# A change to a kernel

A Trainium2 kernel in Tile for eight cores. Each change is traced through the code before it is run; then its result is given, and at the end why.

## The reference

~~~python
import numpy as np
import jax
import jax.numpy as jnp
def _softmax(x, axis=-1):
    return jax.nn.softmax(x, axis=axis)
def _gelu(x):
    return jax.nn.gelu(x, approximate=True)
def _silu(x):
    return jax.nn.silu(x)
def _sigmoid(x):
    return jax.nn.sigmoid(x)
def _layernorm(x, axis=-1, eps=1e-05):
    m = jnp.mean(x, axis=axis, keepdims=True)
    v = jnp.var(x, axis=axis, keepdims=True)
    return (x - m) / jnp.sqrt(v + eps)
def _scatter_add(tgt, idx, src, axis=0):
    return tgt.at[idx].add(src)
def _segment_sum(src, seg, n):
    return jax.ops.segment_sum(src, seg, n)
kernel_name = 'mk_prb_d1_jaxref_r8_d8fdde'
def setup_float32(seed: int=0):
    np.random.seed(seed)
    _w = jnp.asarray
    def _L0_attn_setup():
        import jax, jax.numpy as jnp
        import numpy as np
        FEATS = 128
        HEAD = 16
        HEAD_DIM = FEATS // HEAD
        EPS = 1e-12
        def _l2norm(t):
            n = jnp.sqrt(jnp.sum(t * t, axis=-1, keepdims=True))
            return t / jnp.maximum(n, EPS)
        key = jax.random.key(0)
        ks = jax.random.split(key, 10)
        s = 0.02
        inp = {'x': jax.random.normal(ks[0], (4, 256, FEATS), dtype=jnp.float32), 'Wq': jax.random.normal(ks[1], (FEATS, FEATS), dtype=jnp.float32) * s, 'bq': jnp.zeros((FEATS,), dtype=jnp.float32), 'Wk': jax.random.normal(ks[2], (FEATS, FEATS), dtype=jnp.float32) * s, 'bk': jnp.zeros((FEATS,), dtype=jnp.float32), 'Wv': jax.random.normal(ks[3], (FEATS, FEATS), dtype=jnp.float32) * s, 'bv': jnp.zeros((FEATS,), dtype=jnp.float32), 'Wo': jax.random.normal(ks[4], (FEATS, FEATS), dtype=jnp.float32) * s, 'bo': jnp.zeros((FEATS,), dtype=jnp.float32), 'm': jnp.full((HEAD,), 0.5, dtype=jnp.float32)}
        return inp
    _L0_attn_in = _L0_attn_setup()
    def _L0_ffn_setup():
        import jax, jax.numpy as jnp
        import numpy as np
        D_MODEL = 128
        HIDDEN = 512
        N_EXPERTS = 8
        TOP_K = 2
        key = jax.random.key(0)
        k_x, k_r, k_w1, k_w2 = jax.random.split(key, 4)
        x = jax.random.normal(k_x, (2, 128, D_MODEL), dtype=jnp.float32)
        Wr = jax.random.normal(k_r, (D_MODEL, N_EXPERTS), dtype=jnp.float32) * 0.02
        W1 = jax.random.normal(k_w1, (N_EXPERTS, D_MODEL, HIDDEN), dtype=jnp.float32) * 0.02
        W2 = jax.random.normal(k_w2, (N_EXPERTS, HIDDEN, D_MODEL), dtype=jnp.float32) * 0.02
        return {'x': x, 'Wr': Wr, 'W1': W1, 'W2': W2}
    _L0_ffn_in = _L0_ffn_setup()
    _d = {'L0_attn_x': _L0_attn_in['x'], 'L0_attn_Wq': _L0_attn_in['Wq'], 'L0_attn_bq': _L0_attn_in['bq'], 'L0_attn_Wk': _L0_attn_in['Wk'], 'L0_attn_bk': _L0_attn_in['bk'], 'L0_attn_Wv': _L0_attn_in['Wv'], 'L0_attn_bv': _L0_attn_in['bv'], 'L0_attn_Wo': _L0_attn_in['Wo'], 'L0_attn_bo': _L0_attn_in['bo'], 'L0_attn_m': _L0_attn_in['m'], 'L0_ffn_Wr': _L0_ffn_in['Wr'], 'L0_ffn_W1': _L0_ffn_in['W1'], 'L0_ffn_W2': _L0_ffn_in['W2']}
    _x0 = _d['L0_attn_x']
    _d['L0_attn_x'] = jax.random.normal(jax.random.fold_in(jax.random.key(0), 1), (32, 256, 128), dtype=_x0.dtype)
    del _x0
    return _d
def reference_float32(L0_attn_x, L0_attn_Wq, L0_attn_bq, L0_attn_Wk, L0_attn_bk, L0_attn_Wv, L0_attn_bv, L0_attn_Wo, L0_attn_bo, L0_attn_m, L0_ffn_Wr, L0_ffn_W1, L0_ffn_W2):
    def _L0_attn_ref(x, Wq, bq, Wk, bk, Wv, bv, Wo, bo, m):
        import jax, jax.numpy as jnp
        import numpy as np
        FEATS = 128
        HEAD = 16
        HEAD_DIM = FEATS // HEAD
        EPS = 1e-12
        def _l2norm(t):
            n = jnp.sqrt(jnp.sum(t * t, axis=-1, keepdims=True))
            return t / jnp.maximum(n, EPS)
        b, n, f = x.shape
        def proj(W, bias):
            y = x @ W + bias
            return y.reshape(b, n, HEAD, HEAD_DIM).transpose(0, 2, 1, 3)
        q = _l2norm(proj(Wq, bq))
        k = _l2norm(proj(Wk, bk))
        v = proj(Wv, bv)
        sim = jnp.einsum('bhid,bhjd->bhij', q, k)
        sigma_m = jax.nn.sigmoid(m).reshape(1, HEAD, 1, 1)
        scaling = jnp.asarray(n, dtype=x.dtype) ** sigma_m
        attn = sim / scaling
        out = jnp.einsum('bhij,bhjd->bhid', attn, v)
        out = out.transpose(0, 2, 1, 3).reshape(b, n, f)
        return out @ Wo + bo
    def _L0_ffn_ref(x, Wr, W1, W2):
        import jax, jax.numpy as jnp
        import numpy as np
        D_MODEL = 128
        HIDDEN = 512
        N_EXPERTS = 8
        TOP_K = 2
        B, S, D = x.shape
        flat = x.reshape(-1, D)
        logits = flat @ Wr
        top_vals, top_idx = jax.lax.top_k(logits, TOP_K)
        weights = jax.nn.softmax(top_vals, axis=-1)
        top1 = top_idx[:, 0]
        w_top1 = weights[:, 0]
        h = jax.nn.gelu(jnp.einsum('td,edh->teh', flat, W1), approximate=False)
        y = jnp.einsum('teh,ehd->ted', h, W2)
        y_sel = jnp.take_along_axis(y, top1[:, None, None], axis=1)[:, 0, :]
        out = (w_top1[:, None] * y_sel).reshape(B, S, D)
        return out
    x = L0_attn_x
    xn = _layernorm(x, axis=-1)
    x = x + _L0_attn_ref(xn, L0_attn_Wq, L0_attn_bq, L0_attn_Wk, L0_attn_bk, L0_attn_Wv, L0_attn_bv, L0_attn_Wo, L0_attn_bo, L0_attn_m) + _L0_ffn_ref(xn, L0_ffn_Wr, L0_ffn_W1, L0_ffn_W2)
    return x
_drawn_inputs = setup_float32
def setup_float32(seed=0):
    import zlib
    import numpy as np
    out = dict(_drawn_inputs(seed))
    spreads = {'L0_attn_bq': (0.0, 0.642),
     'L0_attn_bk': (0.0, 0.312),
     'L0_attn_bv': (0.0, 0.311),
     'L0_attn_bo': (0.0, 0.1),
     'L0_attn_m': (0.5, 0.6)}
    factors = {'L0_attn_Wk': 3.613, 'L0_attn_Wv': 3.775}
    for name, (base, spread) in spreads.items():
        noise = np.random.default_rng([zlib.crc32(name.encode()), seed]).standard_normal(out[name].shape)
        drawn = base * np.exp(spread * noise) if base else spread * noise
        out[name] = jnp.asarray(drawn.astype(out[name].dtype))
    for name, factor in factors.items():
        out[name] = (out[name] * factor).astype(out[name].dtype)
    return out
def setup_inputs():
    return {k: jnp.asarray(v).astype(jnp.bfloat16) for k, v in setup_float32(0).items()}
def reference(**inputs):
    out = reference_float32(**{k: v.astype(jnp.float32) for k, v in inputs.items()})
    return jax.tree.map(lambda v: v.astype(jnp.bfloat16), out)
~~~

## The kernel

This version passes the check below. Parts that the changes do not touch are left out, as marked.

~~~python
import math
from contextlib import ExitStack
import concourse.bass as bass
import concourse.tile as tile
from concourse import mybir
from concourse.libnrt import (
    PhysicalAddress,
    get_dma_mask_from_physical,
    logical_to_physical_core_id,
)
BF = mybir.dt.bfloat16
F16 = mybir.dt.float16
# ... lines 13 to 17 left out
ENG = mybir.EngineType
NB = 4
W = 64
SP = 256
# ... lines 22 to 41 stand in the diff
            for d in o[2]:
                users[d].append(i)
        prio = [0.0] * n
# ... lines 45 to 50 stand in the diff
        while left:
            cand = []
            for i in left:
                name, eng, deps, fn, alloc, boost = ops[i]
                if any(fin[d] is None for d in deps):
                    continue
                slot = 0.0
                if alloc and len(held[alloc]) >= self.bufs[alloc]:
                    rel = users[held[alloc][-self.bufs[alloc]]]
                    if any(fin[u] is None for u in rel):
                        continue
                    slot = max(fin[u] for u in rel) + 200
                best = None
# ... lines 64 to 71 stand in the diff
                    if best is None or key < best[3]:
                        best = (st + c, st, e, key)
                cand.append((best[1], -prio[i], i, best))
            t0 = min(c[0] for c in cand)
            st, _, i, best = min((c for c in cand if c[0] <= t0 + 60), key=lambda c: c[1])
            fin[i], on[i] = best[0], best[2]
            free[best[2]] = best[0]
            past[best[2]] = best[1] >= T_IF
            if ops[i][4]:
                held[ops[i][4]].append(i)
# ... lines 82 to 97 stand in the diff
def f32ps(n):
    return {"act": 51 + 0.833 * n, "dve": 66 + 1.04 * n}
def kernel(tc, ins, outs):
    nc = tc.nc
    out = outs[0]
    x = ins["L0_attn_x"]
    pe, dve, act, pool = nc.tensor, nc.vector, nc.scalar, nc.gpsimd
    engs = {"pe": pe, "dve": dve, "act": act, "pool": pool}
    def copy(e, o, i):
        if e == "act":
            act.copy(out=o, in_=i)
        else:
            engs[e].tensor_copy(out=o, in_=i)
    with ExitStack() as st:
        cst = st.enter_context(tc.tile_pool(name="cst", bufs=1))
        bufs = {"a": 2, "h": 2, "x": 2, "o": 1, "r": 1}
        pp_ = {t: st.enter_context(tc.tile_pool(name="ps" + t, bufs=b, space=bass.MemoryType.PSUM))
               for t, b in bufs.items()}
        def ps(tag, shape, dt, name):
            return pp_[tag].tile(shape, dt, name=name, tag=tag)
        def ct(shape, dt, name):
            return cst.tile(shape, dt, name=name)
# ... lines 120 to 131 stand in the diff
        nc.sync.dma_start(out=xsv[:, 0:2], in_=xv[:, 0:2])
        nc.scalar.dma_start(out=wr[:], in_=ins["L0_ffn_Wr"][:, :])
        nc.sync.dma_start(out=xsv[:, 2:4], in_=xv[:, 2:4])
        for i, n in enumerate(("q", "k", "v")):
            nc.sync.dma_start(out=wqkv[:, i * 128:(i + 1) * 128], in_=ins["L0_attn_W" + n][:, :])
        w1v = ins["L0_ffn_W1"][:, :, :].rearrange("e d h -> d e h")
        w2v = ins["L0_ffn_W2"][:, :, :].rearrange("e (p c) d -> p e c d", c=4)
        cc = st.enter_context(tc.collective(replica_groups=[list(range(8))], shared_outs=[g[:] for g in G], sems=NB))
        with tc.manual_schedule():
            ones = ct([128, 128], BF, "ones")
            dve.memset(ones[:], 1.0)
            warm = ps("o", [128, 128], F32, "warm")
            def spin(n):
# ... lines 145 to 158 stand in the diff
            scr = ct([128, 1], F32, "scr")
            act.activation(out=scr[:], in_=one1[:], func=ACT.Gelu)
            ident = ct([128, 128], BF, "ident")
            pool.affine_select(out=ident[:], in_=ones[:], compare_op=ALU.is_equal, fill=0.0,
# ... lines 163 to 166 left out
            pool.iota(ebase[:], pattern=[[0, 4], [-SP, 8]], base=7 * SP, channel_multiplier=0,
                      allow_small_or_imprecise_dtypes=True)
            ltri = ct([128, 128], BF, "ltri")
            pool.affine_select(out=ltri[:], in_=ones[:], compare_op=ALU.is_gt, fill=0.0,
                               base=0, pattern=[[1, 128]], channel_multiplier=-1)
            sel0 = ct([128, 128], BF, "sel0")
            dve.memset(sel0[:], 0.0)
            dve.memset(sel0[0:1, :], 1.0)
# ... lines 175 to 181 stand in the diff
            bmask = ct([128, 16, 8], BF, "bmask")
            kc = ct([128, 4], F32, "kc")
            for i, v in enumerate((math.e, 1.0 / 256, -0.5, -1.0)):
                dve.memset(kc[:, i:i + 1], v)
            wrh = ct([128, 8], BF, "wrh")
            wrl = ct([128, 8], BF, "wrl")
            xT = ct([128, 8, 128], BF, "xT")
# ... lines 189 to 195 stand in the diff
            pp = ct([128, 8], F32, "pp")
            pp16 = ct([128, 8], F16, "pp16")
            gd = ct([128, 8], F32, "gd")
# ... lines 199 to 205 stand in the diff
            gts = ct([128, NB, 4], F32, "gts")
            ppb = ct([128, 8, 128], F16, "ppb")
            hs = ct([128, NB, 4, 2, 4, W], BF, "hs")
            ys = ct([128, NB, 4, 128], BF, "ys")
            yu = ct([128, NB, 4, 128], BF, "yu")
            xnT = ct([128, 8, 128], BF, "xnT")
            qkv = ct([128, 8, 384], BF, "qkv")
            sq = ct([128, 8, 256], BF, "sq")
# ... lines 214 to 219 stand in the diff
            qT = ct([128, 8, 128], BF, "qT")
            em = ct([128, 3], F32, "em")
# ... lines 222 to 233 stand in the diff
                          allow_small_or_imprecise_dtypes=True)
                pool.iota(slot[64:128, :], pattern=[[2 * SP, 4]], base=SP, channel_multiplier=1,
                          allow_small_or_imprecise_dtypes=True)
                pool.tensor_copy(out=ident16[:], in_=ident[:])
            add("c1", {"pool": 400}, ["x0"], f, boost=3000)
            def f(e):
                pool.affine_select(out=bm1[:], in_=ones[:].rearrange("p (h k) -> p h k", h=16),
                                   compare_op=ALU.is_ge, fill=0.0, base=0,
                                   pattern=[[-8, 16], [0, 8]], channel_multiplier=1)
                pool.affine_select(out=bmask[:], in_=bm1[:], compare_op=ALU.is_ge, fill=0.0, base=7,
                                   pattern=[[8, 16], [0, 8]], channel_multiplier=-1)
            add("c2", {"pool": 800}, ["c1"], f, boost=2000)
            def f(e):
                pool.tensor_scalar(out=em[:, 0:1], in0=mh[:], scalar1=-1.0, scalar2=80.0, op0=ALU.mult, op1=ALU.min)
                pool.tensor_tensor(out=em[:, 1:2], in0=kc[:, 0:1], in1=em[:, 0:1], op=ALU.pow)
                pool.tensor_scalar(out=em[:, 2:3], in0=em[:, 1:2], scalar1=1.0, scalar2=None, op0=ALU.add)
                pool.tensor_tensor(out=em[:, 2:3], in0=em[:, 2:3], in1=kc[:, 3:4], op=ALU.pow)
                pool.tensor_tensor(out=em[:, 0:1], in0=kc[:, 1:2], in1=em[:, 2:3], op=ALU.pow)
            add("isc", {"pool": 2200}, ["m", "c2"], f, boost=1000)
            add("msc", {"dve": 196}, ["isc"], lambda e: dve.tensor_scalar(
                out=msc[:], in0=bmask[:].rearrange("p h k -> p (h k)"), scalar1=em[:, 0:1], scalar2=None, op0=ALU.mult))
            def f(e):
                t_["rp"] = ps("x", [128, 8], F32, "rp")
                pe.matmul(t_["rp"][:], lhsT=cen[:], rhs=wr[:], start=True, stop=True)
            add("rp", pec(8), ["wr"], f, "x")
            def f(e):
# ... lines 260 to 270 stand in the diff
                    for i in range(4):
                        pe.transpose(p[:, i, :], xs[:, 4 * h + i, :], ident[:])
                add(f"T{h}", pec(512, 4), [f"x{h}"], f, "a")
                add(f"xTc{h}", {"act": 478, "dve": 331}, [f"T{h}"],
                    lambda e, h=h: copy(e, xT[:, hs_(h), :], t_["xT", h][:]))
                for t in range(4 * h, 4 * h + 4):
                    add(f"bn{t}", {"dve": 202}, [f"x{h}"], lambda e, t=t: dve.bn_stats(out=stt[:, t, :], in_=xs[:, t, :]))
                def f(e, h=h):
                    for t in range(4 * h, 4 * h + 4):
                        dve.bn_aggr(out=mv[:, t, :], in_=stt[:, t, :])
                add(f"bna{h}", {"dve": 300}, [f"bn{t}" for t in range(4 * h, 4 * h + 4)], f)
                def f(e, h=h):
                    pool.tensor_scalar(out=rstd[:, hs_(h)], in0=mv[:, hs_(h), 1], scalar1=LN_EPS, scalar2=None, op0=ALU.add)
# ... lines 284 to 292 stand in the diff
                        t = 4 * h + i
                        pe.matmul(lg[:, i, :], lhsT=xT[:, t, :], rhs=wrh[:], start=True, stop=False)
                        pe.matmul(lg[:, i, :], lhsT=xT[:, t, :], rhs=wrl[:], start=False, stop=True)
                add(f"lg{h}", {"pe": 200}, [f"xTc{h}", "wrhl"], f, "rx"[h])
                def f(e, h=h):
                    for i in range(4):
                        dve.max(out=top[:, 4 * h + i, :], in_=t_["lg", h][:, i, :])
                add(f"mx{h}", {"dve": 300}, [f"lg{h}"], f)
                add(f"oh{h}", {"dve": 102}, [f"mx{h}", f"lg{h}"], lambda e, h=h: dve.tensor_tensor(
                    out=oh[:, hs_(h), :], in0=t_["lg", h][:], in1=top[:, hs_(h), 0:1].to_broadcast([128, 4, 8]),
                    op=ALU.is_equal))
                def f(e, h=h):
                    rk = t_["rk", h] = ps("hh"[h], [128, 2, 2, 8], F32, "rk")
                    oh4 = oh[:, hs_(h), :].rearrange("p (b j) e -> p b j e", j=2)
                    pe.matmul(rk[:], lhsT=sel0[:], rhs=ebase[:], start=True, stop=False)
                    pe.matmul(rk[:], lhsT=ltri[:], rhs=oh[:, hs_(h), :], start=False, stop=False)
                    pe.matmul(rk[:, :, 1, :], lhsT=ones[:], rhs=oh4[:, :, 0, :], start=False, stop=True)
                add(f"rk{h}", {"pe": 90}, [f"oh{h}"], f, "hh"[h])
                add(f"pt{h}", {"dve": 102}, [f"rk{h}"], lambda e, h=h: dve.tensor_tensor(
                    out=pt[:, hs_(h), :], in0=t_["rk", h][:].rearrange("p b j e -> p (b j) e"),
                    in1=oh[:, hs_(h), :], op=ALU.mult))
                add(f"pp{h}", {"dve": 102}, [f"pt{h}"], lambda e, h=h: dve.tensor_reduce(
                    out=pp[:, hs_(h)], in_=pt[:, hs_(h), :], axis=AX.X, op=ALU.max))
                if h == 1:
                    def f(e):
                        cn = t_["cn"] = ps("r", [128, 4, 8], F32, "cn")
                        oh4 = oh[:].rearrange("p (b j) e -> p b j e", j=2)
                        for j in range(2):
                            pe.matmul(cn[:], lhsT=ones[:], rhs=oh4[:, :, j, :], start=(j == 0), stop=(j == 1))
                    add("cn", {"pe": 60}, ["oh0", "oh1"], f, "r")
                    add("cmax", {"dve": 102}, ["cn"], lambda e: dve.tensor_reduce(
# ... lines 324 to 337 stand in the diff
            add("gd", {"dve": 250}, ["mx0", "mx1", "rstd0", "rstd1"], f)
            add("th", {"act": 100}, ["gd"], lambda e: act.activation(out=gd[:], in_=gd[:], func=ACT.Tanh, scale=0.5))
            add("gtb", {"dve": 73}, ["th"], lambda e: dve.tensor_scalar(
                out=gtb[:], in0=gd[:], scalar1=0.5, scalar2=0.5, op0=ALU.mult, op1=ALU.add))
            for b in range(NB):
                h = b // 2
                for j in range(2):
                    t = 2 * b + j
                    add(f"s{t}", {"dve": 263}, [f"pp{h}"], lambda e, t=t: dve.tensor_scalar(
                        out=s_t[:, t, :], in0=iotas[:].rearrange("p e w -> p (e w)"),
                        scalar1=pp[:, t:t + 1], scalar2=None, op0=ALU.is_equal))
                def f(e, b=b):
                    xg = t_["xg", b] = ps("x", [128, 512], F32, "xg")
                    for j in range(2):
                        pe.matmul(xg[:], lhsT=xn[:, 2 * b + j, :], rhs=s_t[:, 2 * b + j, :], start=(j == 0), stop=(j == 1))
                add(f"xg{b}", pec(1024, 2), [f"{n}{2 * b + j}" for n in ("s", "xn") for j in range(2)], f, "x")
                add(f"xgc{b}", f32ps(512), [f"xg{b}"], lambda e, b=b: copy(e, xgs[:, b, :], t_["xg", b][:]))
                def f(e, b=b):
                    gp = t_["gp", b] = ps("r", [128, 4], F32, "gp")
                    for c in range(4):
                        for j in range(2):
                            pe.matmul(gp[:, c:c + 1], lhsT=s_t[:, 2 * b + j, c * 128:(c + 1) * 128],
                                      rhs=gtb[:, 2 * b + j:2 * b + j + 1], start=(j == 0), stop=(j == 1))
                add(f"gp{b}", {"pe": 200}, ["gtb", f"s{2 * b}", f"s{2 * b + 1}"], f, "r")
                add(f"gpc{b}", {"dve": 70, "act": 60}, [f"gp{b}"], lambda e, b=b: copy(e, gts[:, b, :], t_["gp", b][:]))
            for h in range(2):
                def f(e, h=h):
                    pb = t_["pb", h] = ps("a", [128, 4, 128], F32, "pb")
                    for i in range(4):
                        t = 4 * h + i
                        pe.matmul(pb[:, i, :], lhsT=pp16[:, t:t + 1].to_broadcast([128, 128]), rhs=ident16[:],
                                  start=True, stop=True)
                add(f"pb{h}", pec(512, 4), [f"pc{h}", "c1"], f, "a")
                add(f"pbc{h}", f32ps(512), [f"pb{h}"], lambda e, h=h: copy(e, ppb[:, hs_(h), :], t_["pb", h][:]))
            for h in range(2):
                for c in range(4):
                    add(f"sT{h}{c}", {"dve": 263}, [f"pbc{h}", "c1"], lambda e, h=h, c=c: dve.tensor_scalar(
                        out=sT[:, h, c, :], in0=ppb[:, hs_(h), :].rearrange("p j t -> p (j t)"),
                        scalar1=slot[:, c:c + 1], scalar2=None, op0=ALU.is_equal))
            for h in range(2):
                def f(e, h=h):
# ... lines 379 to 386 stand in the diff
                    def f(e, t=t, by_act=by_act):
# ... lines 388 to 399 stand in the diff
                            act.activation(out=sq[:, t, :], in_=qkv[:, t, 0:256], func=ACT.Square)
                        else:
                            engs[e].tensor_tensor(out=sq[:, t, :], in0=qkv[:, t, 0:256], in1=qkv[:, t, 0:256], op=ALU.mult)
# ... lines 403 to 409 stand in the diff
                        out=t.bitcast(I32), in0=s.bitcast(I32), scalar1=1, scalar2=None, op0=ALU.logical_shift_right)),
# ... lines 411 to 423 stand in the diff
                    last = [f"nw{h}_{k}"]
                for b in (2 * h, 2 * h + 1):
                    for t in (2 * b, 2 * b + 1):
                        add(f"qkn{t}", {"pool": 569, "dve": 335}, last, lambda e, t=t: engs[e].tensor_tensor(
                            out=qkn[:, t, :].rearrange("p (g k) -> p g k", k=8),
                            in0=qkv[:, t, 0:256].rearrange("p (g k) -> p g k", k=8),
                            in1=ny[:, t, :].unsqueeze(2).to_broadcast([128, 32, 8]), op=ALU.mult))
                    def f(e, b=b):
                        vk = t_["vk", b] = ps("a", [128, 128], F32, "vk")
                        for j in range(2):
                            pe.matmul(vk[:], lhsT=qkv[:, 2 * b + j, 256:384], rhs=qkn[:, 2 * b + j, 128:256],
                                      start=(j == 0), stop=(j == 1))
# ... lines 436 to 438 left out
                    def f(e, b=b):
                        p = t_["qT", b] = ps("a", [128, 2, 128], BF, "qT_ps")
                        for j in range(2):
                            pe.transpose(p[:, j, :], qkn[:, 2 * b + j, 0:128], ident[:])
# ... lines 443 to 445 left out
                    def f(e, b=b):
                        m = t_["mb", b] = ps("a", [128, 128], F32, "mb_ps")
                        pe.matmul(m[:], lhsT=vkm[:, b, :], rhs=wo[:], start=True, stop=True)
                    add(f"mb{b}", pec(128, 1), [f"vkm{b}", "wo"], f, "a")
                    add(f"mbc{b}", f32ps(128), [f"mb{b}"], lambda e, b=b: copy(e, mb[:, b, :], t_["mb", b][:]))
            w1c = w1[:].rearrange("d e (p c) -> d e c p", c=4)
            for b in range(NB):
                for e2 in range(4):
                    def f(e, b=b, e2=e2):
                        hps = t_["h", b, e2] = ps("h", [128, 2, 4, W], F32, "hps")
                        for i in range(2):
                            g = 2 * e2 + i
                            for c in range(4):
                                pe.matmul(hps[:, i, c, :], lhsT=w1c[:, 7 - g, c, :], rhs=xgs[:, b, g * W:(g + 1) * W],
                                          start=True, stop=True)
# ... lines 461 to 490 stand in the diff
                        pe.matmul(rt[:, j, :], lhsT=qT[:, 2 * b + j, :], rhs=mb[:, b, :], start=(j == 0), stop=False)
# ... lines 492 to 497 left out
                add(f"ra{b}", pec(256), [f"qTc{b}", f"mbc{b}"], fa, "o")
                if b in POOL_GATED:
                    add(f"rt{b}", pec(1024), [f"ra{b}", f"ysc{b}"] + sts,
                        lambda e, b=b: [ff(e, b, j, range(4)) for j in range(2)])
                    add(f"o{b}", {"dve": 335}, [f"ra{b}", f"rt{b}", f"xb{b}"], lambda e, b=b: dve.tensor_tensor(
                        out=o_sb[b][:], in0=t_["rt", b][:], in1=xb[:, 2 * b:2 * b + 2, :], op=ALU.add),
                        boost=(3 - b) * 2500)
                else:
                    add(f"rt{b}", pec(512), [f"ra{b}", f"ysc{b}0"] + sts,
                        lambda e, b=b: [ff(e, b, j, range(2)) for j in range(2)])
                    for j in range(2):
# ... lines 509 to 518 stand in the diff
                    sk = ct([128, 2, 512], BF, "sk")
                    skT = ct([128, 4, 256], BF, "skT")
                    hk = ct([128, 4, 2, 4, W], BF, "hk")
                    xgk = ct([128, 512], BF, "xgk")
                    yk = ct([128, 4, 128], BF, "yk")
# ... lines 524 to 530 stand in the diff
                    with tc.For_i(0, 7):
                        dve.tensor_scalar(out=pk[:], in0=pk[:], scalar1=-32.0, scalar2=None, op0=ALU.add)
# ... lines 533 to 539 stand in the diff
                            p = ps("o", [128, 512], F32, "k_xg")
                            for j in range(2):
                                pe.matmul(p[:], lhsT=xk[:, j, :], rhs=sk[:, j, :], start=(j == 0), stop=(j == 1))
                            act.copy(out=xgk[:], in_=p[:])
                            for e2 in range(4):
                                p = ps("o", [128, 2, 4, W], F32, "k_h")
                                for i in range(2):
                                    g = 2 * e2 + i
# ... lines 548 to 550 left out
                                act.activation(out=hk[:, e2], in_=p[:], func=ACT.Gelu)
                            p = ps("o", [128, 4, 128], F32, "k_y")
                            for e2 in range(4):
                                for c in range(4):
                                    for i in range(2):
                                        pe.matmul(p[64 * i:64 * i + 64, e2, :], lhsT=hk[:, e2, i, c, :],
                                                  rhs=w2[:, 7 - 2 * e2 - i, c, :], start=(c == 0), stop=(c == 3))
                            act.copy(out=yk[:], in_=p[:])
                            p = ps("o", [128, 4, 256], BF, "k_sT")
# ... lines 560 to 562 left out
                            act.copy(out=skT[:], in_=p[:])
                            p = ps("o", [128, 2, 128], F32, "k_o")
                            for j in range(2):
                                for c in range(4):
                                    pe.matmul(p[:, j, :], lhsT=skT[:, c, j * 128:(j + 1) * 128], rhs=yk[:, c, :],
# ... lines 568 to 575 stand in the diff
            rank = arm.logical % 8
            root = logical_to_physical_core_id(arm.logical - rank)
# ... lines 578 to 592 left out
~~~

## The check

Each version is built for the chip and then run in the instruction-level simulator with its race detector on. The run must end, and the outputs must be finite and agree with the reference within bounds. A version can fail by a data race, a semaphore race, a deadlock, NaN or inf, wrong values, a read of memory that it has not written, or a refusal by the build. The simulator fills memory that was never written with NaN and refuses most reads of bytes that still belong to an earlier tile. Tile gives a tile its slot at its first write; tiles of one tag take their slots in the order in which the code first writes them, while other ready work may be reordered; a deadlock over slots is found when the kernel is built.

## Change 1, to the kernel above

~~~diff
--- before.py
+++ after.py
@@ -22,20 +22,22 @@
 LN_EPS = 1e-5
 L2_EPS = 1e-12
 PE_RATE = 1.93
-T_IF = 11000
+T_IF = 9600
+BIAS = {}
 FILL_END = 9500
 POOL_GATED = (0, 1, 2)
 LOAD = {"dve": 1.5, "act": 1.3, "pool": 0.8}
 def input_shard_spec():
     return {"L0_attn_x": (("core_a", "core_b", "hbm"), None, None)}
 class Order:
-    def __init__(self, bufs):
+    def __init__(self, bufs, bias=(), pre=(), post=()):
+        self.bias, self.pre, self.post = dict(bias), pre, post
         self.ops, self.idx, self.bufs = [], {}, bufs
     def add(self, name, eng, deps, fn, alloc=None, boost=0):
         eng = dict(eng)
         self.idx[name] = len(self.ops)
         self.ops.append((name, eng, [self.idx[d] for d in deps], fn, alloc, boost))
-    def emit(self, fill, branch):
+    def emit(self, fill, load, branch):
         ops, n = self.ops, len(self.ops)
         users = [[] for _ in range(n)]
         for i, o in enumerate(ops):
@@ -45,6 +47,7 @@
         for i in reversed(range(n)):
             down = max((prio[u] + 200 for u in users[i]), default=0.0)
             prio[i] = max(down, ops[i][5]) + min(ops[i][1].values())
+        prio = [p + self.bias.get(o[0], 0) for p, o in zip(prio, ops)]
         fin, on, free = [None] * n, [None] * n, {}
         held = {t: [] for t in self.bufs}
         order, left, past = [], set(range(n)), {}
@@ -64,8 +67,10 @@
                 for e, c in eng.items():
                     st = max([free.get(e, 0.0), slot] + [fin[d] + (120 if on[d] == e else 220) * (e != "pe" or on[d] != e)
                                                           for d in deps])
+                    if name.startswith(self.post):
+                        st = max(st, T_IF)
                     if st >= T_IF and not past.get(e):
-                        st = max(st, max(free.get(e, 0.0), T_IF) + 600)
+                        st = max(st, max(free.get(e, 0.0), T_IF) + 500)
                     if e == "pe" and st < 5000:
                         c *= 1.6
                     key = st + c * LOAD.get(e, 1.0)
@@ -82,16 +87,20 @@
             order.append((st, len(order), i))
             left.remove(i)
         last = None
+        self.fin = {o[0]: f for o, f in zip(ops, fin)}
         for st, _, i in sorted(order):
+            if load is not None and st >= self.fin["cmax"] + 300 and not on[i].startswith("dma"):
+                load()
+                load = None
             if branch is not None and st >= T_IF and not on[i].startswith("dma"):
                 branch()
                 branch = None
+            assert branch is not None or not ops[i][0].startswith(self.pre), ops[i][0]
             if on[i] == "pe":
                 if last is not None and st < FILL_END:
                     fill(int((st - last) * 0.9 / 107))
                 last = fin[i]
             ops[i][3](on[i])
-        self.span = max(fin)
         self.log = [(st, ops[i][0], on[i], fin[i]) for st, _, i in sorted(order)]
 def pec(cols, n=1):
     return {"pe": cols / PE_RATE}
@@ -120,12 +129,13 @@
         xs = ct([128, 8, 128], BF, "xs")
         xv = x[:, :, :].rearrange("b (p j) d -> p b (j d)", j=2)
         xsv = xs[:].rearrange("p (b j) d -> p b (j d)", j=2)
+        xr = ct([128, 8, 128], BF, "xr")
         wr = ct([128, 8], BF, "wr")
         wqkv = ct([128, 384], BF, "wqkv")
         wo = ct([128, 128], BF, "wo")
         w1 = ct([128, 8, 512], BF, "w1")
         w2 = ct([128, 8, 4, 128], BF, "w2")
-        brow = ct([128, 512], BF, "brow")
+        bb = ct([128, 512], BF, "bb")
         mh = ct([128, 1], BF, "mh")
         G = [ct([128, 8, 256], BF, f"G{b}") for b in range(NB)]
         o_sb = [ct([128, 2, 128], BF, f"o{b}") for b in range(NB)]
@@ -145,14 +155,14 @@
                 for _ in range(n):
                     pe.matmul(warm[:], lhsT=ones[:], rhs=ones[:], start=True, stop=True)
             spin(18)
-            dve.memset(brow[:], 0.0)
             for i, n in enumerate(("q", "k", "v", "o")):
-                nc.sync.dma_start(out=brow[0:1, i * 128:(i + 1) * 128], in_=ins["L0_attn_b" + n][:].unsqueeze(0))
+                nc.sync.dma_start(out=bb[:, i * 128:(i + 1) * 128], in_=ins["L0_attn_b" + n][:].unsqueeze(0).to_broadcast([128, 128]))
             for h in (3, 2, 1, 0):
                 nc.sync.dma_start(out=w1[:, 2 * h:2 * h + 2], in_=w1v[:, 2 * h:2 * h + 2])
             nc.sync.dma_start(out=mh[:], in_=ins["L0_attn_m"][:].unsqueeze(1).unsqueeze(2).to_broadcast([16, 8, 1]))
             for h in (1, 0):
                 nc.sync.dma_start(out=w2[:, 4 * h:4 * h + 4], in_=w2v[:, 4 * h:4 * h + 4])
+            nc.sync.dma_start(out=xr[:].rearrange("p (b j) d -> p b (j d)", j=2), in_=xv[:])
             nc.sync.dma_start(out=wo[:], in_=ins["L0_attn_Wo"][:, :])
             one1 = ct([128, 1], F32, "one1")
             dve.memset(one1[:], 1.0)
@@ -175,7 +185,7 @@
             iotas = ct([128, 8, W], F16, "iotas")
             pool.iota(iotas[:], pattern=[[SP, 8], [1, W]], base=0, channel_multiplier=0,
                       allow_small_or_imprecise_dtypes=True)
-            dve.memset(iotas[:, :, 32:64], -1.0)
+            dve.memset(iotas[:, :, 32:64], -1000.5)
             slot = ct([128, 4], F32, "slot")
             ident16 = ct([128, 128], F16, "ident16")
             bm1 = ct([128, 16, 8], BF, "bm1")
@@ -189,7 +199,6 @@
             stt = ct([128, 8, 6], F32, "stt")
             mv = ct([128, 8, 2], F32, "mv")
             rstd = ct([128, 8], F32, "rstd")
-            nmr = ct([128, 8], F32, "nmr")
             top = ct([128, 8, 8], F32, "top")
             oh = ct([128, 8, 8], BF, "oh")
             pt = ct([128, 8, 8], F32, "pt")
@@ -199,7 +208,6 @@
             gtb = ct([128, 8], BF, "gtb")
             xn = ct([128, 8, 128], BF, "xn")
             xb = ct([128, 8, 128], F32, "xb")
-            bb = ct([128, 512], BF, "bb")
             s_t = ct([128, 8, 512], BF, "s_t")
             sT = ct([128, 2, 4, 512], BF, "sT")
             xgs = ct([128, NB, 512], BF, "xgs")
@@ -214,6 +222,7 @@
             ss = ct([128, 8, 32], F32, "ss")
             ny = ct([128, 8, 32], F32, "ny")
             nt = ct([128, 8, 32], F32, "nt")
+            nu = ct([128, 8, 32], F32, "nu")
             qkn = ct([128, 8, 256], BF, "qkn")
             vkm = ct([128, 4, 128], BF, "vkm")
             mb = ct([128, 4, 128], BF, "mb")
@@ -222,12 +231,12 @@
             msc = ct([128, 128], F32, "msc")
             cmax = ct([128, 1], I32, "cmax")
             t_ = {}
-            S = Order(bufs)
+            S = Order(bufs, BIAS, ("pp", "mx", "bna", "cmax"), ("xb",))
             add = S.add
             hs_ = lambda h: slice(4 * h, 4 * h + 4)
-            for n, t in (("x0", 2400), ("x1", 2980), ("wr", 2400), ("wqkv", 4300), ("b", 5500), ("m", 7500),
+            for n, t in (("x0", 2400), ("x1", 2980), ("wr", 2400), ("wqkv", 4300), ("b", 5500), ("m", 9300),
                          ("w1_0", 6500), ("w1_1", 7200), ("w1_2", 8000), ("w1_3", 8800),
-                         ("w2", 11500), ("wo", 11800)):
+                         ("w2", 12300), ("xr", 13100), ("wo", 13300)):
                 add(n, {"dma_" + n: t}, [], lambda e: None)
             def f(e):
                 pool.iota(slot[0:64, :], pattern=[[2 * SP, 4]], base=0, channel_multiplier=1,
@@ -260,11 +269,6 @@
                 dve.tensor_copy(out=wrh[:], in_=t_["rp"][:])
                 dve.tensor_tensor(out=wrl[:], in0=t_["rp"][:], in1=wrh[:], op=ALU.subtract)
             add("wrhl", {"dve": 260}, ["rp"], f)
-            def f(e):
-                t_["bb"] = ps("a", [128, 512], F32, "bb_ps")
-                pe.matmul(t_["bb"][:], lhsT=sel0[:], rhs=brow[:], start=True, stop=True)
-            add("bbp", pec(512), ["b"], f, "a")
-            add("bb", f32ps(512), ["bbp"], lambda e: copy(e, bb[:], t_["bb"][:]))
             for h in range(2):
                 def f(e, h=h):
                     p = t_["xT", h] = ps("a", [128, 4, 128], BF, "xT_ps")
@@ -284,9 +288,6 @@
                     pool.tensor_tensor(out=rstd[:, hs_(h)], in0=rstd[:, hs_(h)], in1=kc[:, 2:3].to_broadcast([128, 4]),
                                        op=ALU.pow)
                 add(f"rstd{h}", {"pool": 1280}, [f"bna{h}"], f)
-                add(f"nmr{h}", {"dve": 73}, [f"rstd{h}"], lambda e, h=h: dve.scalar_tensor_tensor(
-                    out=nmr[:, hs_(h)], in0=mv[:, hs_(h), 0], scalar=-1.0, in1=rstd[:, hs_(h)],
-                    op0=ALU.mult, op1=ALU.mult))
                 def f(e, h=h):
                     lg = t_["lg", h] = ps("rx"[h], [128, 4, 8], F32, "lg")
                     for i in range(4):
@@ -324,14 +325,9 @@
                         out=cmax[:], in_=t_["cn"][:], axis=AX.XY, op=ALU.max), boost=30000)
                 add(f"pc{h}", {"pool": 130, "dve": 73}, [f"pp{h}"], lambda e, h=h: copy(e, pp16[:, hs_(h)], pp[:, hs_(h)]))
                 for t in range(4 * h, 4 * h + 4):
-                    def f(e, t=t):
-                        if e == "act":
-                            act.activation(out=xn[:, t, :], in_=xs[:, t, :], func=ACT.Identity,
-                                           scale=rstd[:, t:t + 1], bias=nmr[:, t:t + 1])
-                        else:
-                            engs[e].tensor_scalar(out=xn[:, t, :], in0=xs[:, t, :], scalar1=rstd[:, t:t + 1],
-                                              scalar2=nmr[:, t:t + 1], op0=ALU.mult, op1=ALU.add)
-                    add(f"xn{t}", {"dve": 223, "act": 387, "pool": 421}, [f"nmr{h}"], f)
+                    add(f"xn{t}", {"dve": 223, "pool": 421}, [f"rstd{h}"], lambda e, t=t: engs[e].tensor_scalar(
+                        out=xn[:, t, :], in0=xs[:, t, :], scalar1=mv[:, t, 0:1], scalar2=rstd[:, t:t + 1],
+                        op0=ALU.subtract, op1=ALU.mult))
             def f(e):
                 dve.tensor_tensor(out=gd[:], in0=top[:, :, 0], in1=top[:, :, 1], op=ALU.subtract)
                 dve.tensor_tensor(out=gd[:], in0=gd[:], in1=rstd[:], op=ALU.mult)
@@ -379,8 +375,8 @@
                     p = t_["xnT", h] = ps("a", [128, 4, 128], BF, "xnT_ps")
                     for i in range(4):
                         pe.transpose(p[:, i, :], xn[:, 4 * h + i, :], ident[:])
-                add(f"xnT{h}", pec(512, 4), [f"xn{t}" for t in range(4 * h, 4 * h + 4)], f, "a")
-                add(f"xnTc{h}", {"dve": 331, "act": 478}, [f"xnT{h}"],
+                add(f"nT{h}", pec(512, 4), [f"xn{t}" for t in range(4 * h, 4 * h + 4)], f, "a")
+                add(f"nTc{h}", {"dve": 331, "act": 478}, [f"nT{h}"],
                     lambda e, h=h: copy(e, xnT[:, hs_(h), :], t_["xnT", h][:]))
                 for t in range(4 * h, 4 * h + 4):
                     by_act = t % 4 != 3
@@ -388,12 +384,12 @@
                         qp = t_["qp", t] = ps("a", [128, 384], F32, "qp")
                         pe.matmul(qp[:], lhsT=xnT[:, t, :], rhs=wqkv[:], start=True, stop=not by_act)
                         if by_act:
-                            pe.matmul(qp[:], lhsT=sel0[:], rhs=brow[:, 0:384], start=False, stop=True)
-                    add(f"qp{t}", pec(768 if by_act else 384, 1), [f"xnTc{h}", "wqkv", "b", "bb"], f, "a")
+                            pe.matmul(qp[:], lhsT=sel0[:], rhs=bb[:, 0:384], start=False, stop=True)
+                    add(f"qp{t}", pec(768 if by_act else 384, 1), [f"nTc{h}", "wqkv", "b"], f, "a")
                     if by_act:
                         add(f"qkv{t}", {"act": 371}, [f"qp{t}"], lambda e, t=t: act.copy(out=qkv[:, t, :], in_=t_["qp", t][:]))
                     else:
-                        add(f"qkv{t}", {"dve": 470}, [f"qp{t}", "bb"], lambda e, t=t: dve.tensor_tensor(
+                        add(f"qkv{t}", {"dve": 470}, [f"qp{t}", "b"], lambda e, t=t: dve.tensor_tensor(
                             out=qkv[:, t, :], in0=t_["qp", t][:], in1=bb[:, 0:384], op=ALU.add))
                     def f(e, t=t):
                         if e == "act":
@@ -403,7 +399,7 @@
                     add(f"sq{t}", {"pool": 625, "act": 306}, [f"qkv{t}"], f)
                     add(f"ss{t}", {"dve": 335}, [f"sq{t}"], lambda e, t=t: dve.tensor_reduce(
                         out=ss[:, t, :], in_=sq[:, t, :].rearrange("p (g k) -> p g k", k=8), axis=AX.X, op=ALU.add))
-                s_, y_, n_ = (v[:, hs_(h), :] for v in (ss, ny, nt))
+                s_, y_, n_, u_ = (v[:, hs_(h), :] for v in (ss, ny, nt, nu))
                 newton = [
                     ({"dve": 135}, lambda e, s=s_: dve.tensor_scalar_max(s, s, L2_EPS * L2_EPS)),
                     ({"dve": 135}, lambda e, s=s_, t=n_: dve.tensor_scalar(
@@ -411,13 +407,15 @@
                     ({"dve": 135}, lambda e, y=y_, t=n_: dve.tensor_scalar(
                         out=y.bitcast(I32), in0=t.bitcast(I32), scalar1=-1.0, scalar2=float(0x5F3759DF),
                         op0=ALU.mult, op1=ALU.add))]
-                for _ in range(2):
-                    newton += [
-                        ({"dve": 202, "pool": 411}, lambda e, y=y_, t=n_: engs[e].tensor_tensor(out=t, in0=y, in1=y, op=ALU.mult)),
-                        ({"dve": 202}, lambda e, s=s_, t=n_: dve.scalar_tensor_tensor(
-                            out=t, in0=t, scalar=-0.5, in1=s, op0=ALU.mult, op1=ALU.mult)),
-                        ({"dve": 202}, lambda e, y=y_, t=n_: dve.scalar_tensor_tensor(
-                            out=y, in0=t, scalar=1.5, in1=y, op0=ALU.add, op1=ALU.mult))]
+                tt = {"dve": 202, "pool": 411}
+                newton += [
+                    (tt, lambda e, s=s_, y=y_, t=n_: engs[e].tensor_tensor(out=t, in0=y, in1=s, op=ALU.mult)),
+                    (tt, lambda e, y=y_, t=n_: engs[e].tensor_tensor(out=t, in0=t, in1=y, op=ALU.mult)),
+                    ({"dve": 135}, lambda e, u=u_, t=n_: dve.tensor_scalar(
+                        out=u, in0=t, scalar1=0.375, scalar2=-1.25, op0=ALU.mult, op1=ALU.add)),
+                    (tt, lambda e, u=u_, t=n_: engs[e].tensor_tensor(out=u, in0=u, in1=t, op=ALU.mult)),
+                    ({"dve": 202}, lambda e, y=y_, u=u_: dve.scalar_tensor_tensor(
+                        out=y, in0=u, scalar=1.875, in1=y, op0=ALU.add, op1=ALU.mult))]
                 last = [f"ss{t}" for t in range(4 * h, 4 * h + 4)]
                 for k, (c, fn) in enumerate(newton):
                     add(f"nw{h}_{k}", c, last, fn)
@@ -461,30 +459,32 @@
                     add(f"f1{b}{e2}", pec(512, 8), [f"xgc{b}", f"w1_{e2}"], f, "h")
                     add(f"ge{b}{e2}", {"act": 478}, [f"f1{b}{e2}"], lambda e, b=b, e2=e2: act.activation(
                         out=hs[:, b, e2], in_=t_["h", b, e2][:], func=ACT.Gelu))
-                for e2 in range(4):
-                    def f(e, b=b, e2=e2):
-                        if e2 == 0:
+                parts = [range(4)] if b in POOL_GATED else [range(0, 2), range(2, 4)]
+                for k, es in enumerate(parts):
+                    def f(e, b=b, k=k, es=es):
+                        if k == 0:
                             t_["y", b] = ps("x", [128, 4, 128], F32, "yp")
-                        for c in range(4):
-                            for i in range(2):
-                                pe.matmul(t_["y", b][64 * i:64 * i + 64, e2, :], lhsT=hs[:, b, e2, i, c, :],
-                                          rhs=w2[:, 7 - 2 * e2 - i, c, :], start=(c == 0), stop=(c == 3))
-                    add(f"f2{b}{e2}", {"pe": 291}, [f"ge{b}{e2}", "w2"] + ([f"f2{b}{e2 - 1}"] if e2 else []), f,
-                        "x" if e2 == 0 else None)
+                        for e2 in es:
+                            for c in range(4):
+                                for i in range(2):
+                                    pe.matmul(t_["y", b][64 * i:64 * i + 64, e2, :], lhsT=hs[:, b, e2, i, c, :],
+                                              rhs=w2[:, 7 - 2 * e2 - i, c, :], start=(c == 0), stop=(c == 3))
+                    add(f"f2{b}{k}", {"pe": 291 * len(es) + 109}, [f"ge{b}{e2}" for e2 in es] + ["w2"] + [f"f2{b}0"] * k, f,
+                        "x" if k == 0 else None)
                 if b in POOL_GATED:
-                    add(f"yc{b}", {"act": 478}, [f"f2{b}{e2}" for e2 in range(4)], lambda e, b=b: copy(e, yu[:, b], t_["y", b][:]))
+                    add(f"yc{b}", {"act": 478}, [f"f2{b}0"], lambda e, b=b: copy(e, yu[:, b], t_["y", b][:]))
                     add(f"ysc{b}", {"pool": 1150}, [f"yc{b}", f"gpc{b}"], lambda e, b=b: pool.tensor_tensor(
                         out=ys[:, b], in0=yu[:, b], in1=gts[:, b, :].unsqueeze(2).to_broadcast([128, 4, 128]), op=ALU.mult))
                 else:
                     for k in range(2):
                         v = slice(2 * k, 2 * k + 2)
-                        add(f"ysc{b}{k}", {"dve": 335}, [f"f2{b}{2 * k + 1}", f"f2{b}{2 * k}", f"f2{b}0", f"gpc{b}"],
+                        add(f"ysc{b}{k}", {"dve": 335}, [f"f2{b}{k}", f"f2{b}0", f"gpc{b}"],
                             lambda e, b=b, v=v: dve.tensor_tensor(
                                 out=ys[:, b, v], in0=t_["y", b][:, v, :],
                                 in1=gts[:, b, v].unsqueeze(2).to_broadcast([128, 2, 128]), op=ALU.mult))
-                add(f"xb{b}", {"pool": 600}, ["bb"], lambda e, b=b: pool.tensor_tensor(
-                    out=xb[:, 2 * b:2 * b + 2, :], in0=xs[:, 2 * b:2 * b + 2, :],
-                    in1=bb[:, 384:512].unsqueeze(1).to_broadcast([128, 2, 128]), op=ALU.add), boost=30000)
+                add(f"xb{b}", {"pool": 600}, ["b", "xr"], lambda e, b=b: pool.tensor_tensor(
+                    out=xb[:, 2 * b:2 * b + 2, :], in0=xr[:, 2 * b:2 * b + 2, :],
+                    in1=bb[:, 384:512].unsqueeze(1).to_broadcast([128, 2, 128]), op=ALU.add))
                 def fa(e, b=b):
                     rt = t_["rt", b] = ps("o", [128, 2, 128], F32, "rt")
                     for j in range(2):
@@ -509,10 +509,11 @@
                         add(f"rt{b}{j}", pec(256), [f"rt{b}", f"ysc{b}1"], lambda e, b=b, j=j: ff(e, b, j, range(2, 4)))
                         add(f"o{b}{j}", {"dve": 202}, [f"ra{b}", f"rt{b}{j}", f"xb{b}"], lambda e, b=b, j=j: dve.tensor_tensor(
                             out=o_sb[b][:, j, :], in0=t_["rt", b][:, j, :], in1=xb[:, 2 * b + j, :], op=ALU.add))
+            def load():
+                t_["n"] = nc.values_load(cmax[0:1, 0:1], engines=(ENG.PE, ENG.DVE, ENG.Activation, ENG.Pool, ENG.SP),
+                                         min_val=0, max_val=SP)
             def overflow():
-                n = nc.values_load(cmax[0:1, 0:1], engines=(ENG.PE, ENG.DVE, ENG.Activation, ENG.Pool, ENG.SP),
-                                   min_val=0, max_val=256)
-                with tc.If(n > 320, preferred_fallthrough_block=False):
+                with tc.If(t_["n"] > 32, preferred_fallthrough_block=False):
                     pk = ct([128, 8], F32, "pk")
                     gk = ct([128, 8], F32, "gk")
                     xk = ct([128, 2, 128], BF, "xk")
@@ -524,7 +525,14 @@
                     ok = ct([128, 2, 128], F32, "ok")
                     gc = ct([128, 2], F32, "gc")
                     dve.tensor_tensor(out=gk[:], in0=top[:, :, 0], in1=top[:, :, 1], op=ALU.subtract)
-                    dve.tensor_tensor(out=gk[:], in0=gk[:], in1=rstd[:], op=ALU.mult)
+                    rk_ = ct([128, 8], F32, "rk_")
+                    pool.tensor_scalar(out=rk_[:], in0=mv[:, :, 1], scalar1=LN_EPS, scalar2=None, op0=ALU.add)
+                    pool.tensor_tensor(out=rk_[:], in0=rk_[:], in1=kc[:, 2:3].to_broadcast([128, 8]), op=ALU.pow)
+                    xa = ct([128, 8, 128], BF, "xa")
+                    for t in range(8):
+                        dve.tensor_scalar(out=xa[:, t, :], in0=xs[:, t, :], scalar1=mv[:, t, 0:1],
+                                          scalar2=rk_[:, t:t + 1], op0=ALU.subtract, op1=ALU.mult)
+                    dve.tensor_tensor(out=gk[:], in0=gk[:], in1=rk_[:], op=ALU.mult)
                     act.activation(out=gk[:], in_=gk[:], func=ACT.Tanh, scale=0.5)
                     dve.tensor_scalar(out=gk[:], in0=gk[:], scalar1=0.5, scalar2=0.5, op0=ALU.mult, op1=ALU.add)
                     dve.tensor_copy(out=pk[:], in_=pp[:])
@@ -533,7 +541,7 @@
                         with tc.For_i(0, 2 * NB, 2) as t0:
                             pc2 = gc
                             dve.tensor_copy(out=pc2[:], in_=pk[:, bass.ds(t0, 2)])
-                            dve.tensor_copy(out=xk[:], in_=xn[:, bass.ds(t0, 2), :])
+                            dve.tensor_copy(out=xk[:], in_=xa[:, bass.ds(t0, 2), :])
                             for j in range(2):
                                 dve.tensor_scalar(out=sk[:, j, :], in0=iotas[:].rearrange("p e w -> p (e w)"),
                                                   scalar1=pc2[:, j:j + 1], scalar2=None, op0=ALU.is_equal)
@@ -568,8 +576,8 @@
                                               start=(c == 0), stop=(c == 3))
                             dve.tensor_tensor(out=ok[:], in0=p[:], in1=gk[:, bass.ds(t0, 2)].unsqueeze(2).to_broadcast([128, 2, 128]),
                                               op=ALU.mult)
-                            dve.tensor_tensor(out=xb[:, bass.ds(t0, 2), :], in0=xb[:, bass.ds(t0, 2), :], in1=ok[:], op=ALU.add)
-            S.emit(spin, overflow)
+                            dve.tensor_tensor(out=xr[:, bass.ds(t0, 2), :], in0=xr[:, bass.ds(t0, 2), :], in1=ok[:], op=ALU.add)
+            S.emit(spin, load, overflow)
         ov = out[:, :, :].rearrange("(r b) (p j) d -> p b r (j d)", r=8, j=2)
         of = [o[:].rearrange("p j d -> p (j d)") for o in o_sb]
         for arm in tc.SwitchCoreId([ENG.Pool, ENG.SP], n=128):
~~~

### Trace

1. Hunks, in order.
 - Constants: `T_IF` goes from 11000 to 9600, and `BIAS` is new and empty.
 - `Order`: takes `bias`, `pre` and `post`; `emit` takes `load`; the penalty becomes 500; `self.fin` and an assert arrive, and `self.span` goes.
 - Tiles: `xr` (2 KiB per partition), `bb` filled by DMA in place of `brow`, and `nu` are new; `nmr` is gone.
 - DMAs: four broadcast bias loads and one load of `xr` on sync.
 - `iotas[:, :, 32:64]` becomes -1000.5.
 - `xn` is computed as subtract then multiply, on DVE or Pool.
 - `bbp`/`bb` ops are removed; `xnT*` ops are renamed `nT*`.
 - The two Newton rounds become one cubic step.
 - `f2` ops are merged; `xb` reads `xr` and comes after the branch.
 - `values_load` moves ahead; the branch tests `> 32`, builds `rk_` and `xa`, and adds into `xr`.

2. Can `t_["n"]` be missing when `overflow` is called? `load()` runs at the first non-DMA op with `st >= self.fin["cmax"] + 300`, and the branch at the first with `st >= 9600`. The chain to `cmax` is x1 2980, T1 near 3630, xTc1 near 4180, lg1 near 4720, mx1 near 5240, oh1 near 5460, cn near 5780, `cmax` near 6100. Other DVE work, such as eight `bn` at 202 and two `bna` at 300 (about 2200 together), can add to this, and `boost=30000` lifts the whole chain. So the load likely lands below about 8700, and it is tested before the branch within an op.

3. Can the assert fire? It covers `pp`, `mx`, `bna` and `cmax`. The `pp` ops follow `oh1` by three short ops, near 6300 without contention. `bna1` needs only `x1` and 1100 ns of DVE. All sit well below 9600. The tuple `("xb",)` matches only `xb0` to `xb3`, and `max(st, T_IF)` puts them after the branch; if one is first, `branch()` still runs before its function.

4. Does the branch body now execute? The old test was `n > 320` with `max_val=256`, so it never ran. A block has 256 tokens over 8 experts, a mean of 32, so the largest of 32 counts exceeds 32 almost surely. The body must therefore be right.

5. Who writes what the branch reads? `top` comes from `mx`, `mv` from `bna`, `pp` from `pp0/1`; `iotas`, `kc` and `ident` are early constants. `xs`, `w1`, `w2` and `xr` come from DMAs issued earlier in the code, for which Tile adds the waits. The old reads of `rstd` and `xn`, possibly unwritten at 9600, are replaced by `rk_` and `xa`, written at the head of the branch. `rk_` is (var + eps) to the power -0.5 on Pool, like `rstd`. `xa[:, t]` is (xs - mean) times `rk_`; both scalars are F32 `[128, 1]` operands, which the Trainium skill requires to share a dtype.

6. Are the shifted ranks right? Slot group g matches 256g to 256g+31. Trip one subtracts 32: ranks 32 to 63 become 0 to 31, while rank 0 of g=1 becomes 224, matching nothing. For g=0, rank 31 becomes -1, which would have matched the old filler -1.0; -1000.5 is exact in F16 and no integer equals it. Trip four subtracts 128: ranks 128 to 159 match. Trip seven subtracts 224: rank 224 becomes 0, rank 255 becomes 31, and rank 0 of g=1 becomes 32, beside the window. Each overflowing token is served once.

7. What does the main path do with rank 32 to 63? `sT` still matches the 64 `slot` values, but `s_t` has no column there, so `xgs`, Gelu and `ys` are zero. Nothing is counted twice.

8. Inner loop: `t0` is 0, 2, 4, 6. `xk` is `[128,2,128]`, `sk` gives 512 columns, and `k_xg` is 2 KiB, one bank; `k_h` is 2·4·64·4 = 2048 bytes; `k_sT` in BF is 2048; `k_o` is 1024. All use tag `"o"` with one slot, each evacuated before the next first write. Some transpose and matmul lines are left out. `warm` shares the tag: could a later `spin` write it after `k_xg`? Fill needs `st < 9500`, the branch `st >= 9600`, and emission is sorted. `ra0` waits on `vkm0`; `m` is at 9300 and `isc` takes 2200, so if the hidden dependency on `msc` is as its name suggests, it follows the branch too.

9. Loop control: `values_load` names PE, DVE, Activation, Pool and SP, so every engine branches alike inside a core. Counts lie in 0 to 256, inside the stated bounds. Ops before the branch depend only on ops of smaller `st`, so no engine enters the If owing work to another.

10. `xr` in BF: each token gets one nonzero addition, and zero additions are exact, so one extra rounding of the size of the output's own. `xb` then reads `xr` after the branch, in code order, plus `bb[:, 384:512]`. That the adds precede the read follows from `xb` being held to `T_IF`.

11. Bias: `bb` is broadcast to 128 rows. The PE form uses `sel0`, whose only nonzero row is row 0, so the product is bias row 0 on each output partition, added once. The DVE form adds `bb` directly. Both depend on `"b"`.

12. The cubic step: t = s·y·y, u = (0.375t - 1.25)·t, y becomes y(u + 1.875). At t = 1 the factor is 1. A starting error near 3.4 percent leaves about 1e-4, below BF rounding. `n_` and `u_` are distinct tiles.

13. `f2` merges: for b in 0 to 2 one op allocates `"x"` and `yc` reads it. For b=3, `f230` allocates, `f231` depends on it by `[f"f2{b}0"] * k`, and both `ysc3k` keep `f230`, so the slot model sees every reader. A start on a later `e2` clears bits in the bank, but earlier columns are complete, and the two `i` groups lie in different quadrants.

14. Space: `xr` 2 KiB, `xa` 2 KiB, `nu` 1 KiB, `rk_` 32 bytes, less `brow` 1 KiB and `nmr` 32 bytes: about 4 KiB. The printed large tiles (`G` 16, `hs` 16, `w1` 8, `w2` 8 KiB and smaller ones) stay far below 208 KiB.

15. Weighing: the riskiest new access is the branch, now really taken, reading normalised rows and adding into `xr`. The local `xa`/`rk_` and `post=("xb",)` close it, and the filler -1000.5 closes the false match. What remains is the nested dynamic loop with partly hidden lines, running for the first time. The forecast is a pass.

Verdict before the run: it passes the check (chance of passing: 75 in 100).

### Result

The version passed the check.

## Why change 1 passed

A near version gave wrong values:

~~~text
AssertionError: relative error 1.018851e-01 > 2e-2
assert 0.10188511137562085 < 0.02
~~~

From that version to this one:

~~~diff
--- before.py
+++ after.py
@@ -186,5 +186,5 @@
             pool.iota(iotas[:], pattern=[[SP, 8], [1, W]], base=0, channel_multiplier=0,
                       allow_small_or_imprecise_dtypes=True)
-            dve.memset(iotas[:, :, 32:64], -1.0)
+            dve.memset(iotas[:, :, 32:64], -1000.5)
             slot = ct([128, 4], F32, "slot")
             ident16 = ct([128, 128], F16, "ident16")
~~~

The overflow branch could most easily have broken. The change turns `n > 320`, which a count of at most 256 never met, into `t_["n"] > 32`, so the branch is live for any core whose largest count exceeds 32.

Inside, `tc.For_i(0, 7)` subtracts 32 per trip and `sk` is built by `ALU.is_equal` against all 512 entries of `iotas`, fillers included. With filler -1.0, group 0's rank 31 becomes -1 on the first trip, and rank 63 on the second if the count reaches that far. Such a token equals all 8·32 = 256 filler columns. It is gathered 256 times, run through whichever experts those columns belong to, summed back through `skT` and added into `xr`. The result is finite and wrong. The near version differs only in that memset and gave `relative error 1.018851e-01 > 2e-2`.

The passing line is `dve.memset(iotas[:, :, 32:64], -1000.5)`. Ranks are integers, the lowest after seven trips is 0 - 224 = -224, and -1000.5 is exact in F16, so no filler can match. The rule comes from the code: a sentinel must lie outside every value the compared operand takes. In the main path `pp` is never negative, so -1.0 is harmless there; the near run therefore also shows that the branch ran.

On a chip. No chip run of this version is shown, and a pass in the simulator leaves that open.

The trace in hindsight. The forecast was right. Step 6 decided it: group 0's rank 31 becomes -1, "which would have matched the old filler -1.0". Step 4 supplied the other half, that the branch now runs.

Step 10 is false in "each token gets one nonzero addition": only ranks of 32 and above get one; ranks 0 to 31 match no column in any of the seven trips and get only zeros. The conclusion on rounding stands.

The near failure settles that the branch executes in the simulator, and the pass settles only that its loops, partly left out, and its additions into `xr` keep the values within bounds. It does not show that every overflowing token is served rightly: the kernel before the change, whose branch never ran and whose `iotas` gave ranks 32 and above no column, passed too. Step 8 rested partly on unseen lines for `vkm` and part of the branch body. No second fault was named.

To carry over. When a change makes a dormant branch live and that branch shifts values before an equality match, check every sentinel in the table against the whole shifted range, not only against the range the main path uses.
